# A change to a kernel

A Trainium2 kernel in Tile for eight cores. Each change is traced through the code before it is run; then its result is given, and at the end why.

## The inputs

From the reference program:

~~~python
kernel_name = 'mk_audio_tower_d1_tok_audfeat768_r4_43c7cb'
~~~

The reference program's inputs, by name, type and shape, before any split over the cores:

~~~text
x: bfloat16 [64, 256, 192]
L0_tok_gamma: bfloat16 [192]
L0_tok_beta: bfloat16 [192]
L0_tok_w: bfloat16 [192]
L0_tok_b: bfloat16 [1]
L0_attn_w_key: bfloat16 [512, 192]
L0_attn_w_value: bfloat16 [512, 192]
L0_attn_w_query: bfloat16 [512, 192]
L0_attn_w_gate: bfloat16 [8, 192]
L0_attn_w_out: bfloat16 [192, 512]
L0_ffn_gate_w: bfloat16 [192, 16]
L0_ffn_gate_b: bfloat16 [16]
L0_ffn_bias: bfloat16 [16]
L0_ffn_Wu: bfloat16 [16, 192, 128]
L0_ffn_bu: bfloat16 [16, 128]
L0_ffn_Wg: bfloat16 [16, 192, 128]
L0_ffn_bg: bfloat16 [16, 128]
L0_ffn_Wd: bfloat16 [16, 128, 192]
L0_ffn_bd: bfloat16 [16, 192]
L0_ffn_sWu: bfloat16 [192, 128]
L0_ffn_sbu: bfloat16 [128]
L0_ffn_sWg: bfloat16 [192, 128]
L0_ffn_sbg: bfloat16 [128]
L0_ffn_sWd: bfloat16 [128, 192]
L0_ffn_sbd: bfloat16 [192]
~~~

## The kernel

This version passes the check below.

~~~python
import contextlib
import ml_dtypes
import numpy as np
import concourse.bass as bass
import concourse.tile as tile
from concourse import mybir
F32 = mybir.dt.float32
I32 = mybir.dt.int32
BF = mybir.dt.bfloat16
ALU = mybir.AluOpType
ACTF = mybir.ActivationFunctionType
AX = mybir.AxisListType
PE = mybir.EngineType.PE
SP = mybir.EngineType.SP
DVE = mybir.EngineType.DVE
ACT = mybir.EngineType.Activation
POOL = mybir.EngineType.Pool
NB, D, S = 8, 192, 179
NH, E, HID = 8, 16, 128
DECAY = 0.95
EPS = 1e-5
TINY = -1e-30
NC_ = 6
QC = 4 * S
LAST = S - 160
TN = [128] * 5 + [4 * LAST]
NG = 6
HALF = 7
def input_shard_spec():
    return {}
def _consts():
    p = np.arange(128)
    s = p % 32
    t32 = np.tile(np.arange(32), 4)
    t19 = np.tile(np.arange(LAST), 4)
    hi = np.zeros((128, D))
    hi[np.arange(64), 128 + np.arange(64)] = 1
    hi[64 + np.arange(64), np.arange(64)] = 1
    mask = np.zeros((128, 204))
    mask[:, :128] = np.where(t32[None, :] > s[:, None], DECAY ** t32[None, :], 0.0)
    mask[:, 128:] = np.where(t19[None, :] > s[:, None], DECAY ** t19[None, :], 0.0)
    j = np.arange(256)
    thr = [np.where(j[None, :] < (128 * t + p)[:, None], TINY, 0.0) for t in range(2)]
    hb = [("eye", np.eye(128)), ("thr0", thr[0]), ("thr1", thr[1]),
          ("iota", np.broadcast_to(np.arange(D)[None, :], (128, D)))]
    h2 = [("ihi", hi), ("d32", np.broadcast_to(DECAY ** t32[None, :], (128, 128))),
          ("d19", np.broadcast_to(DECAY ** t19[None, :], (128, 4 * LAST)))]
    f = [("mask", mask), ("cg", np.stack([DECAY ** (-0.5 * (32.0 * c + s + 1.0)) for c in range(NC_)], 1))]
    out = []
    for group, dt in ((hb, ml_dtypes.bfloat16), (h2, ml_dtypes.bfloat16), (f, np.float32)):
        off, cols = {}, 0
        for name, a in group:
            off[name] = (cols, cols + a.shape[1])
            cols += a.shape[1]
        out.append((np.concatenate([a for _, a in group], 1).astype(dt), off))
    code = np.ascontiguousarray(np.broadcast_to((15 - np.arange(E, dtype=np.int32))[None, :], (128, E)))
    return out, code
def kernel(tc: tile.TileContext, ins: dict, outs: list) -> None:
    nc = tc.nc
    V = nc.vector
    A = nc.scalar
    G = nc.gpsimd
    T = nc.tensor
    out = outs[0][:, :, :]
    ins = {k: v[tuple(slice(None) for _ in v.shape)] for k, v in ins.items()}
    x = ins["x"]
    ((c1, o1), (c2, o2), (c3, o3)), code = _consts()
    c1_d = nc.inline_tensor(c1, name="c1_d")
    c2_d = nc.inline_tensor(c2, name="c2_d")
    c3_d = nc.inline_tensor(c3, name="c3_d")
    code_d = nc.inline_tensor(code, name="code_d")
    wt_d = nc.dram_tensor("wt_d", [NG, E, 256], BF)
    with contextlib.ExitStack() as es:
        P1 = es.enter_context(tc.sbuf_pool(name="p1", bufs=1))
        W2 = es.enter_context(tc.sbuf_pool(name="w2", bufs=2))
        W3 = es.enter_context(tc.sbuf_pool(name="w3", bufs=3))
        W6 = es.enter_context(tc.sbuf_pool(name="w6", bufs=11))
        W5 = es.enter_context(tc.sbuf_pool(name="w5", bufs=5))
        W7 = es.enter_context(tc.sbuf_pool(name="w7", bufs=8))
        W4 = es.enter_context(tc.sbuf_pool(name="w4", bufs=4))
        PS = es.enter_context(tc.psum_pool(name="ps", bufs=1))
        def ps(tag, bufs, shape=(128, 512), dt=F32):
            return PS.tile(list(shape), dt, tag=tag, bufs=bufs, name=tag)
        def misc(shape=(128, 512), dt=F32):
            return ps("misc", 3, shape, dt)
        def ubank(shape=(128, 512), dt=F32):
            return ps("u", 2, shape, dt)
        def gbank(shape=(128, 512), dt=F32):
            return ps("g", 2, shape, dt)
        def ybank(shape=(128, 2, D), dt=F32):
            return ps("y", 1, shape, dt)
        x0 = P1.tile([128, 1, 2, 2 * D], BF, name="x0")
        xs = P1.tile([128, NB, 2, 2 * D], BF, name="xs")
        k1 = P1.tile([128, c1.shape[1]], BF, name="k1")
        k2 = P1.tile([128, c2.shape[1]], BF, name="k2")
        k3 = P1.tile([128, c3.shape[1]], F32, name="k3")
        cod = P1.tile([128, E], I32, name="cod")
        C1 = lambda n: k1[:, o1[n][0]:o1[n][1]]
        C2 = lambda n: k2[:, o2[n][0]:o2[n][1]]
        C3 = lambda n: k3[:, o3[n][0]:o3[n][1]]
        eye = C1("eye")
        gb_ = P1.tile([128, 3, D], BF, name="gb_")
        tb = P1.tile([128, 1], BF, name="tb")
        wk = P1.tile([128, 4, 256], BF, name="wk")
        wv = P1.tile([128, 4, 256], BF, name="wv")
        wq = P1.tile([128, 4, D], BF, name="wq")
        wo = P1.tile([128, 2, 512], BF, name="wo")
        wgr = P1.tile([8, 256], BF, name="wgr")
        NE = E + 1
        wul = P1.tile([128, NE, HID], BF, name="wul")
        wgl = P1.tile([128, NE, HID], BF, name="wgl")
        whi = P1.tile([128, NE, HID], BF, name="whi")
        wd = P1.tile([128, NE, D], BF, name="wd")
        brow = P1.tile([64, HID], BF, name="brow")
        bdt = P1.tile([128, D], BF, name="bdt")
        gwl = P1.tile([128, 2, E], BF, name="gwl")
        gbb = P1.tile([128, 2, E], BF, name="gbb")
        gbr = P1.tile([128, E], BF, name="gbr")
        ones = P1.tile([128, 128], BF, name="ones")
        wz = P1.tile([128, 256], BF, name="wz")
        mhalf = P1.tile([128, 2], F32, name="mhalf")
        dmy = P1.tile([128, 1], F32, name="dmy")
        lnT0 = P1.tile([128, 2, D], BF, name="lnT0")
        KV = P1.tile([128, NC_, 2, 2, 256], BF, name="KV")
        order = es.enter_context(contextlib.ExitStack())
        order.enter_context(tc.manual_schedule(engines={PE, DVE, ACT, POOL, SP}))
        V.memset(dmy[:], 0.0)
        V.memset(wgr[:], 0.0)
        V.memset(bdt[:], 0.0)
        V.memset(gwl[:], 0.0)
        V.memset(brow[:], 0.0)
        G.memset(ones[:], 1.0)
        G.memset(gbr[:], 0.0)
        V.memset(lnT0[:, :, S:D], 0.0)
        G.memset(wz[:], 0.0)
        G.memset(mhalf[:], -0.5)
        G.memset(wk[:, :, D:256], 0.0)
        G.memset(wv[:, :, D:256], 0.0)
        G.memset(KV[:, :, :, 0, D:256], 0.0)
        def bcast(nm, n=D):
            return ins[nm].unsqueeze(0).to_broadcast([128, n])
        q = nc.sync
        a_ = nc.scalar
        a_.dma_start(out=x0[:, 0, :, D:2 * D], in_=x[0].rearrange("(t p) d -> p t d", t=2))
        a_.dma_start(out=gb_[:, 0], in_=bcast("L0_tok_gamma"))
        a_.dma_start(out=gb_[:, 1], in_=bcast("L0_tok_w"))
        a_.dma_start(out=gb_[:, 2], in_=bcast("L0_tok_beta"))
        a_.dma_start(out=tb[:], in_=bcast("L0_tok_b", 1))
        A.activation(out=dmy[:], in_=dmy[:], func=ACTF.Silu)
        q.dma_start(out=k1[:], in_=c1_d[:, :])
        pid = nc.sync.partition_id()
        def load_x(b):
            q.dma_start(out=xs[:, b:b + 2, :, D:2 * D].rearrange("p b t d -> p (b t) d"),
                        in_=x[bass.ds(pid * NB + b, 2)].rearrange("b (t p) d -> p (b t) d", t=2))
        q.dma_start(out=wgr[:, 0:D], in_=ins["L0_attn_w_gate"][:, :])
        load_x(0)
        q.dma_start(out=wk[:, :, 0:D], in_=ins["L0_attn_w_key"].rearrange("(a p) d -> p a d", p=128))
        q.dma_start(out=wv[:, :, 0:D], in_=ins["L0_attn_w_value"].rearrange("(a p) d -> p a d", p=128))
        load_x(2)
        q.dma_start(out=wq[:], in_=ins["L0_attn_w_query"].rearrange("(a p) d -> p a d", p=128))
        q.dma_start(out=wo[:, 0], in_=ins["L0_attn_w_out"][0:128])
        q.dma_start(out=wo[0:64, 1], in_=ins["L0_attn_w_out"][128:192])
        q.dma_start(out=k3[:], in_=c3_d[:, :])
        q.dma_start(out=k2[:], in_=c2_d[:, :])
        load_x(4)
        load_x(6)
        q.dma_start(out=gwl[:, 0], in_=ins["L0_ffn_gate_w"][0:128])
        q.dma_start(out=gwl[0:64, 1], in_=ins["L0_ffn_gate_w"][128:192])
        q.dma_start(out=gbr[0:1], in_=ins["L0_ffn_gate_b"].unsqueeze(0))
        q.dma_start(out=gbb[:, 1], in_=bcast("L0_ffn_bias", E))
        q.dma_start(out=cod[:], in_=code_d[:, :])
        q.dma_start(out=brow[0:16], in_=ins["L0_ffn_bu"][:, :])
        q.dma_start(out=brow[16:17], in_=ins["L0_ffn_sbu"].unsqueeze(0))
        q.dma_start(out=brow[32:48], in_=ins["L0_ffn_bg"][:, :])
        q.dma_start(out=brow[48:49], in_=ins["L0_ffn_sbg"].unsqueeze(0))
        q.dma_start(out=bdt[0:16], in_=ins["L0_ffn_bd"][:, :])
        q.dma_start(out=bdt[16:17], in_=ins["L0_ffn_sbd"].unsqueeze(0))
        q.dma_start(out=wul[:, E], in_=ins["L0_ffn_sWu"][0:128])
        q.dma_start(out=wgl[:, E], in_=ins["L0_ffn_sWg"][0:128])
        q.dma_start(out=whi[0:64, E], in_=ins["L0_ffn_sWu"][128:192])
        q.dma_start(out=whi[64:128, E], in_=ins["L0_ffn_sWg"][128:192])
        q.dma_start(out=wd[:, E], in_=ins["L0_ffn_sWd"][:, :])
        for e0, e1 in ((0, 3), (3, E)):
            q.dma_start(out=wul[:, e0:e1], in_=ins["L0_ffn_Wu"][e0:e1, 0:128].rearrange("e d h -> d e h"))
            q.dma_start(out=wgl[:, e0:e1], in_=ins["L0_ffn_Wg"][e0:e1, 0:128].rearrange("e d h -> d e h"))
            q.dma_start(out=whi[0:64, e0:e1], in_=ins["L0_ffn_Wu"][e0:e1, 128:192].rearrange("e d h -> d e h"))
            q.dma_start(out=whi[64:128, e0:e1], in_=ins["L0_ffn_Wg"][e0:e1, 128:192].rearrange("e d h -> d e h"))
            q.dma_start(out=wd[:, e0:e1], in_=ins["L0_ffn_Wd"][e0:e1].rearrange("e h d -> h e d"))
        gw = P1.tile([128, D], F32, name="gw")
        cst = P1.tile([128, 1], F32, name="cst")
        junk0 = P1.tile([128, D], F32, name="junk0")
        eyef = P1.tile([128, 128], F32, name="eyef")
        def lnpart(xt, b, t):
            return xt[:, b, t, 0:D]
        def xpart(xt, b, t):
            return xt[:, b, t, D:2 * D]
        def blk3(xt, b, t, k):
            return xt[:, b, t, 128 * k:128 * k + 128]
        class Stats:
            def __init__(self, xt, b0, nb, nm):
                n2 = nb * 2
                self.xt, self.b0, self.nm = xt, b0, nm
                self.st = P1.tile([128, n2, 6], F32, name=nm + "st")
                self.mv = P1.tile([128, n2, 2], F32, name=nm + "mv")
                self.dc = P1.tile([128, n2], F32, name=nm + "dc")
                self.rs = P1.tile([128, n2], F32, name=nm + "rs")
                self.nmr = P1.tile([128, n2], F32, name=nm + "nmr")
                self.s1 = P1.tile([128, n2], F32, name=nm + "s1")
                self.sc = P1.tile([128, n2], F32, name=nm + "sc")
                self.rk = P1.tile([128, n2], F32, name=nm + "rk")
                self.oh = P1.tile([128, nb, 2, D], BF, name=nm + "oh")
                self.sb = {}
            def bn(self, b):
                for t in range(2):
                    V.bn_stats(out=self.st[:, 2 * b + t], in_=xpart(self.xt, self.b0 + b, t))
            def ag(self, b):
                c2 = slice(2 * b, 2 * b + 2)
                for t in range(2):
                    V.bn_aggr(out=self.mv[:, 2 * b + t], in_=self.st[:, 2 * b + t])
                V.tensor_scalar(out=self.rs[:, c2], in0=self.mv[:, c2, 1], scalar1=EPS, scalar2=None, op0=ALU.add)
                G.tensor_tensor(out=self.rs[:, c2], in0=self.rs[:, c2], in1=mhalf[:], op=ALU.pow)
            def dots(self, b, eng):
                for t in range(2):
                    i = 2 * b + t
                    j = W2.tile([128, D], BF, name="junk")
                    eng.scalar_tensor_tensor(out=j[:], in0=xpart(self.xt, self.b0 + b, t), scalar=self.mv[:, i, 0:1],
                                             in1=gw[:], op0=ALU.subtract, op1=ALU.mult, accum_out=self.dc[:, i:i + 1])
            def score(self, b):
                c2 = slice(2 * b, 2 * b + 2)
                V.tensor_tensor(out=self.s1[:, c2], in0=self.dc[:, c2], in1=self.rs[:, c2], op=ALU.mult)
                V.scalar_tensor_tensor(out=self.nmr[:, c2], in0=self.mv[:, c2, 0], scalar=-1.0, in1=self.rs[:, c2],
                                       op0=ALU.mult, op1=ALU.mult)
                V.tensor_scalar(out=self.sc[:, c2], in0=self.s1[:, c2], scalar1=cst[:], scalar2=None, op0=ALU.add)
            def pe(self, b):
                sb = self.sb[b] = misc((128, 256))
                for t in range(2):
                    i = b * 2 + t
                    T.matmul(sb[:, t * 128:(t + 1) * 128], lhsT=self.sc[:, i:i + 1].to_broadcast([128, 128]),
                             rhs=eyef[:], start=(t == 0), stop=True, skip_group_check=True)
            def ln(self, b, eng=None):
                for t in range(2):
                    i = b * 2 + t
                    o_, i_ = lnpart(self.xt, self.b0 + b, t), xpart(self.xt, self.b0 + b, t)
                    if eng is None:
                        A.activation(out=o_, in_=i_, func=ACTF.Identity, scale=self.rs[:, i:i + 1],
                                     bias=self.nmr[:, i:i + 1])
                    else:
                        eng.tensor_scalar(out=o_, in0=i_, scalar1=self.rs[:, i:i + 1], scalar2=self.nmr[:, i:i + 1],
                                          op0=ALU.mult, op1=ALU.add)
            def rank(self, b):
                for t in range(2):
                    i = b * 2 + t
                    j = W2.tile([128, 256], BF, name="junk2")
                    V.scalar_tensor_tensor(out=j[:], in0=self.sb[b][:], scalar=self.sc[:, i:i + 1], in1=C1("thr%d" % t),
                                           op0=ALU.subtract, op1=ALU.is_gt, accum_out=self.rk[:, i:i + 1])
            def hot(self, b, eng):
                for t in range(2):
                    i = b * 2 + t
                    eng.tensor_scalar(out=self.oh[:, b, t], in0=C1("iota"), scalar1=self.rk[:, i:i + 1], scalar2=None,
                                      op0=ALU.is_equal)
        mps = ybank()
        pa2 = misc()
        def warm(n):
            for _ in range(n):
                T.matmul(pa2[:, 0:256], lhsT=wz[:, 0:128], rhs=wz[:], start=True, stop=True)
        warm(27)
        z = Stats(x0, 0, 1, "z")
        o = Stats(xs, 0, 4, "o")
        w_ = Stats(xs, 4, 4, "w")
        z.bn(0)
        z.ag(0)
        V.tensor_copy(eyef[:], eye)
        wgT = misc((128, 16), BF)
        wgs = P1.tile([128, 16], BF, name="wgs")
        T.transpose(wgT[:, 0:8], wgr[:, 0:128], eye[0:8, 0:8])
        T.transpose(wgT[:, 8:16], wgr[:, 128:256], eye[0:8, 0:8])
        A.copy(wgs[:], wgT[:])
        wge = P1.tile([128, 16, 64], BF, name="wge")
        G.tensor_copy(wge[:], wgs[:].unsqueeze(2).to_broadcast([128, 16, 64]))
        V.tensor_tensor(out=gw[:], in0=gb_[:, 0], in1=gb_[:, 1], op=ALU.mult)
        z.dots(0, V)
        V.scalar_tensor_tensor(out=junk0[:], in0=gb_[:, 2], scalar=1.0, in1=gb_[:, 1], op0=ALU.mult, op1=ALU.mult,
                               accum_out=cst[:])
        V.tensor_tensor(out=cst[:], in0=cst[:], in1=tb[:], op=ALU.add)
        z.score(0)
        z.pe(0)
        z.ln(0, G)
        o.bn(0)
        z.rank(0)
        z.hot(0, V)
        o.ag(0)
        wT = {}
        def turn(nm, w):
            t_ = ubank((128, 2, 512), BF)
            for a in range(4):
                T.transpose(t_[:, 0, a * 128:(a + 1) * 128], w[:, a, 0:128], eye)
                T.transpose(t_[:, 1, a * 128:(a + 1) * 128], w[:, a, 128:256], eye)
            wT[nm] = P1.tile([128, 2, 512], BF, name="wT" + nm)
            A.copy(wT[nm][:], t_[:])
        turn("k", wk)
        turn("v", wv)
        warm(3)
        tp = misc((128, 2, D))
        for blk in range(2):
            for t in range(2):
                T.matmul(tp[:, blk], lhsT=blk3(x0, 0, t, blk), rhs=z.oh[:, 0, t], start=(blk == 0 and t == 0),
                         stop=(t == 1), skip_group_check=True)
        V.tensor_copy(lnT0[:, :, 0:S], tp[:, :, 0:S])
        woT = P1.tile([128, 4, D], BF, name="woT")
        def turn_out(a2):
            t_ = misc((128, 2, 256), BF)
            for a in range(2):
                aa = a2 * 2 + a
                T.transpose(t_[:, a, 0:128], wo[:, 0, aa * 128:(aa + 1) * 128], eye)
                T.transpose(t_[:, a, 128:192], wo[0:64, 1, aa * 128:(aa + 1) * 128], eye[0:64, 0:64])
            A.activation(out=woT[:, 2 * a2:2 * a2 + 2], in_=t_[:, :, 0:D], func=ACTF.Copy, scale=0.05)
        kT0 = P1.tile([128, 4, D], BF, name="kT0")
        vT0 = P1.tile([128, 4, D], BF, name="vT0")
        def kv0(a):
            kv = ubank((128, 2, D))
            zz = gbank((128, D))
            for blk in range(2):
                T.matmul(zz[:], lhsT=wge[:, 8 * blk + 2 * a:8 * blk + 2 * a + 2].rearrange("p a c -> p (a c)"),
                         rhs=lnT0[:, blk], start=(blk == 0), stop=(blk == 1))
            for i, nm in enumerate("kv"):
                for blk in range(2):
                    T.matmul(kv[:, i], lhsT=wT[nm][:, blk, a * 128:(a + 1) * 128], rhs=lnT0[:, blk],
                             start=(i == 0 and blk == 0), stop=(blk == 1), skip_group_check=True)
            th = W2.tile([128, D], F32, name="th0")
            A.activation(out=th[:], in_=zz[:], func=ACTF.Tanh, scale=0.5)
            A.copy(kT0[:, a], kv[:, 0])
            return lambda: V.scalar_tensor_tensor(out=vT0[:, a], in0=th[:], scalar=1.0, in1=kv[:, 1], op0=ALU.add,
                                                  op1=ALU.mult)
        o.dots(0, V)
        warm(6)
        v0 = kv0(0)
        v1 = kv0(1)
        warm(4)
        o.bn(1)
        o.score(0)
        o.pe(0)
        o.ln(0)
        o.ag(1)
        v0()
        v2 = kv0(2)
        o.dots(1, V)
        o.rank(0)
        o.hot(0, G)
        v1()
        warm(6)
        v3 = kv0(3)
        o.score(1)
        o.pe(1)
        turn_out(0)
        warm(4)
        turn_out(1)
        warm(5)
        o.ln(1)
        o.bn(2)
        o.ag(2)
        v2()
        o.dots(2, V)
        v3()
        o.rank(1)
        o.hot(1, G)
        o.score(2)
        o.pe(2)
        o.bn(3)
        o.ag(3)
        o.ln(2, G)
        o.dots(3, V)
        bias = P1.tile([128, 64], F32, name="bias")
        bmin = P1.tile([128, 1], F32, name="bmin")
        bpos = P1.tile([128, E], F32, name="bpos")
        KT = P1.tile([128, NC_, 2, 2, 128], BF, name="KT")
        Mb = P1.tile([128, NC_, 2, D], BF, name="Mb")
        def chunk(c):
            kvs = []
            for hb in range(2):
                kv = (ubank if hb else gbank)((128, 2 * D))
                kvs.append(kv)
                for h4 in range(4):
                    h = hb * 4 + h4
                    r0 = 64 * (h % 2)
                    for i, (l, r) in enumerate([(kT0, wq), (vT0, woT)]):
                        T.matmul(kv[32 * h4:32 * h4 + 32, i * D:(i + 1) * D],
                                 lhsT=l[r0:r0 + 64, h // 2, 32 * c:32 * c + 32], rhs=r[r0:r0 + 64, h // 2],
                                 start=(i == 0), stop=(i == 1), tile_position=(r0, 32 * h4), skip_group_check=True)
            yield
            for hb in range(2):
                A.activation(out=KV[:, c, hb, :, 0:D], in_=kvs[hb][:].rearrange("p (i d) -> p i d", i=2),
                             func=ACTF.Copy, scale=C3("cg")[:, c:c + 1])
            yield
            kt = misc((128, 2, 2, 128), BF)
            for hb in range(2):
                for blk in range(2):
                    T.transpose(kt[:, hb, blk], KV[:, c, hb, 0, 128 * blk:128 * blk + 128], eye)
            if c < NC_ - 1:
                for blk in range(2):
                    for hb in range(2):
                        T.matmul(mps[:, blk], lhsT=KV[:, c, hb, 0, 128 * blk:128 * blk + 128], rhs=KV[:, c, hb, 1, 0:D],
                                 start=(c == 0 and hb == 0 and blk == 0), stop=(hb == 1), skip_group_check=True)
            yield
            A.activation(out=KT[:, c], in_=kt[:], func=ACTF.Copy, scale=float(DECAY ** (32 * c)))
            if c < NC_ - 1:
                A.activation(out=Mb[:, c + 1], in_=mps[:], func=ACTF.Copy, scale=float(DECAY ** (32 * (c + 1))))
            yield
        xTs, xDs = {}, {}
        for g_ in range(NG):
            xTs[g_] = P1.tile([128, 3, 256 if g_ % 3 < 2 else QC - 512], BF, name="xT%d" % g_)
            xDs[g_] = P1.tile([128, 2, 256 if g_ % 3 < 2 else QC - 512], BF, name="xD%d" % g_)
        def gather_mm(qd, pa, k, b4):
            oh = (o, w_)[qd].oh
            for t in range(2):
                T.matmul(pa[:].rearrange("p (c b s) -> p c b s", c=4, b=4)[:, :, b4],
                         lhsT=blk3(xs, qd * 4 + b4, t, k), rhs=oh[:, b4, t, 0:128].rearrange("p (c s) -> p c s", c=4),
                         start=(b4 == 0 and t == 0), stop=(t == 1), skip_group_check=True)
        def decayed(g_, lo):
            n = 256 - lo
            G.tensor_tensor(out=xDs[g_][:, :, lo:256].rearrange("p k (c s) -> p k c s", s=128),
                            in0=xTs[g_][:, 0:2, lo:256].rearrange("p k (c s) -> p k c s", s=128),
                            in1=C2("d32").unsqueeze(1).unsqueeze(1).to_broadcast([128, 2, n // 128, 128]), op=ALU.mult)
        def gather_last(qd, k):
            pb = misc((128, QC - 512))
            oh = (o, w_)[qd].oh
            for b4 in range(4):
                for (a0, n0, n1) in ((b4 * 32, 128, 160), (128 + b4 * LAST, 160, S)):
                    for t in range(2):
                        T.matmul(pb[:, a0:a0 + n1 - n0], lhsT=blk3(xs, qd * 4 + b4, t, k), rhs=oh[:, b4, t, n0:n1],
                                 start=(b4 == 0 and t == 0 and n0 == 128), stop=(t == 1), skip_group_check=True)
            yield
            A.copy(xTs[3 * qd + 2][:, k], pb[:])
            if k < 2:
                G.tensor_tensor(out=xDs[3 * qd + 2][:, k, 0:128], in0=xTs[3 * qd + 2][:, k, 0:128], in1=C2("d32"),
                                op=ALU.mult)
                G.tensor_tensor(out=xDs[3 * qd + 2][:, k, 128:], in0=xTs[3 * qd + 2][:, k, 128:], in1=C2("d19"),
                                op=ALU.mult)
            yield
        def gather1():
            for k in range(3):
                pa = misc()
                for b4 in range(4):
                    gather_mm(1, pa, k, b4)
                yield
                for h in range(2):
                    A.copy(xTs[3 + h][:, k], pa[:, 256 * h:256 * h + 256])
                if k == 2:
                    decayed(3, 128)
                yield
            yield
            decayed(4, 0)
            yield
        grp = {}
        late2 = []
        late = []
        left = []
        mq = []
        def mic(n):
            for _ in range(min(n, len(mq))):
                mq.pop(0)()
        def flush():
            while late:
                late.pop(0)()
        wbfs = [P1.tile([128, 2, 128], BF, name="wbf%d" % i) for i in range(3)]
        for t_ in wbfs:
            G.memset(t_[:], 0.0)
            G.memset(t_[:, :, 16:17], 1.0)
        def front(gi):
            qd, g3 = divmod(gi, 3)
            xT, xD = xTs[gi], xDs[gi]
            ns = [TN[2 * g3], TN[2 * g3 + 1]]
            last = ns[1] != 128
            h1 = W5.tile([128, 2, D], F32, name="h1")
            xtT = W4.tile([128, 2, 256], BF, name="xtT")
            wbf = wbfs[gi % 3]
            mv2 = W2.tile([128, 2, 2], F32, name="mv2")
            st2 = W2.tile([128, 2, 6], F32, name="st2")
            rst = W2.tile([128, 2], F32, name="rst")
            xt = W2.tile([128, 2, 256], BF, name="xt")
            sp = misc((128, 2, 2, 128))
            for j in range(2):
                c = 2 * g3 + j
                for hb in range(2):
                    for blk in range(2):
                        T.matmul(sp[:, j, hb, 0:ns[j]], lhsT=KT[:, c, hb, blk], rhs=xT[:, blk, j * 128:j * 128 + ns[j]],
                                 start=(j == 0 and hb == 0 and blk == 0), stop=(blk == 1), skip_group_check=True)
            yield
            sT = W2.tile([128, 2, 2, 128], BF, name="sT")
            mk = C3("mask")
            if not last:
                V.tensor_tensor(out=sT[:].rearrange("p j h n -> p (j h) n"), in0=sp[:].rearrange("p j h n -> p (j h) n"),
                                in1=mk[:, 0:128].unsqueeze(1).to_broadcast([128, 4, 128]), op=ALU.mult)
            else:
                V.tensor_tensor(out=sT[:, 0], in0=sp[:, 0], in1=mk[:, 0:128].unsqueeze(1).to_broadcast([128, 2, 128]),
                                op=ALU.mult)
                V.tensor_tensor(out=sT[:, 1, :, 0:ns[1]], in0=sp[:, 1, :, 0:ns[1]],
                                in1=mk[:, 128:128 + ns[1]].unsqueeze(1).to_broadcast([128, 2, ns[1]]), op=ALU.mult)
            yield
            hp = misc((128, 2, D))
            for j in range(2):
                c, n = 2 * g3 + j, ns[j]
                cs = slice(j * 128, j * 128 + n)
                o_ = hp[0:n, j]
                mm = [(o_, xT[:, 1, cs], C2("ihi")), (hp[0:n, j, 0:128], xT[:, 0, cs], eye),
                      (hp[0:n, j, 64:192], xT[:, 2, cs], eye)]
                if c > 0:
                    mm += [(o_, xD[:, blk, cs], Mb[:, c, blk]) for blk in range(2)]
                mm += [(o_, sT[:, j, hb, 0:n], KV[:, c, hb, 1, 0:D]) for hb in range(2)]
                for i, (ot, l, r) in enumerate(mm):
                    T.matmul(ot, lhsT=l, rhs=r, start=(i == 0 and j == 0), stop=(i == len(mm) - 1), skip_group_check=True)
            yield
            if last:
                V.memset(mv2[:], 1.0)
                V.memset(h1[:, 1], 0.0)
            if last:
                A.copy(h1[:, 0], hp[:, 0])
                A.copy(h1[0:ns[1], 1], hp[0:ns[1], 1])
            else:
                A.copy(h1[:], hp[:])
            for j in range(2):
                V.bn_stats(out=st2[0:ns[j], j], in_=h1[0:ns[j], j])
            for j in range(2):
                V.bn_aggr(out=mv2[0:ns[j], j], in_=st2[0:ns[j], j])
            V.tensor_scalar(out=rst[:], in0=mv2[:, :, 1], scalar1=EPS, scalar2=None, op0=ALU.add)
            late2.append(lambda: G.tensor_tensor(out=rst[:], in0=rst[:], in1=mhalf[:], op=ALU.pow))
            if gi == 0:
                late2.pop()()
            yield
            yield
            nm2 = W2.tile([128, 2], F32, name="nm2")
            V.scalar_tensor_tensor(out=nm2[:], in0=mv2[:, :, 0], scalar=-1.0, in1=rst[:], op0=ALU.mult, op1=ALU.mult)
            yield
            yield
            for j in range(2):
                A.activation(out=xt[:, j, 0:D], in_=h1[:, j], func=ACTF.Identity, scale=rst[:, j:j + 1],
                             bias=nm2[:, j:j + 1])
            A.copy(xt[:, :, D:256], xt[:, :, 128:D])
            yield
            tp2 = misc((128, 2, 256), BF)
            for j in range(2):
                for blk in range(2):
                    T.transpose(tp2[:, blk, j * 128:(j + 1) * 128], xt[:, j, 128 * blk:128 * blk + 128], eye)
            yield
            A.copy(xtT[:], tp2[:])
            grp[gi] = dict(h1=h1, xtT=xtT, ns=ns, last=last)
            yield
            lgp = misc((128, 2, E))
            for j in range(2):
                for blk in range(2):
                    T.matmul(lgp[:, j], lhsT=xtT[:, blk, j * 128:(j + 1) * 128], rhs=gwl[:, blk],
                             start=(j == 0 and blk == 0), stop=False, skip_group_check=True)
                T.matmul(lgp[:, j], lhsT=ones[:], rhs=gbr[:], start=False, stop=True, skip_group_check=True)
            yield
            r3 = W2.tile([128, 2], F32, name="r3")
            V.tensor_reduce(out=r3[:], in_=lgp[:], axis=AX.X, op=ALU.max, negate=True)
            th = W2.tile([128, 2, E], F32, name="th")
            def tanh():
                for j in range(2):
                    A.activation(out=th[:, j], in_=lgp[:, j], func=ACTF.Tanh, bias=r3[:, j:j + 1])
            late.append(tanh)
            yield
            yield
            lg = W2.tile([128, 2, E], F32, name="lg")
            ex = W2.tile([128, 2, E], F32, name="ex")
            sm = W2.tile([128, 2], F32, name="sm")
            pr = W2.tile([128, 2, E], F32, name="pr")
            s_ = W2.tile([128, 2, E], F32, name="s_")
            gs = W2.tile([128, 2, 8], F32, name="gs")
            m8 = W2.tile([128, 2, 8], F32, name="m8")
            n8 = W2.tile([128, 2, 8], F32, name="n8")
            s2 = s_[:].rearrange("p t (g k) -> p t g k", k=2)
            crow = lambda n: cod[:, 16 - n:16].unsqueeze(1).to_broadcast([128, 2, n])
            def tagged(t_, n):
                V.scalar_tensor_tensor(out=t_[:].bitcast(I32), in0=t_[:].bitcast(I32), scalar=-16, in1=crow(n),
                                       op0=ALU.bitwise_and, op1=ALU.bitwise_or)
            def top(o_, i_):
                for j in range(2):
                    V.max(out=o_[:, j], in_=i_[:, j])
            done = gi
            mq.extend([
                lambda: V.tensor_scalar(out=lg[:], in0=th[:], scalar1=-1.0, scalar2=1.0, op0=ALU.mult, op1=ALU.add),
                lambda: V.reciprocal(lg[:], lg[:]),
                lambda: V.scalar_tensor_tensor(out=ex[:], in0=th[:], scalar=1.0, in1=lg[:], op0=ALU.add, op1=ALU.mult),
                lambda: V.tensor_reduce(out=sm[:], in_=ex[:], axis=AX.X, op=ALU.add),
                lambda: V.reciprocal(sm[:], sm[:]),
                lambda: V.scalar_tensor_tensor(out=pr[:], in0=ex[:], scalar=2.5,
                                               in1=sm[:].unsqueeze(2).to_broadcast([128, 2, E]),
                                               op0=ALU.mult, op1=ALU.mult),
                lambda: V.tensor_tensor(out=s_[:], in0=pr[:], in1=bpos[:].unsqueeze(1).to_broadcast([128, 2, E]),
                                        op=ALU.add),
                lambda: (V.tensor_tensor(out=gs[:], in0=s2[:, :, :, 0], in1=s2[:, :, :, 1], op=ALU.add),
                         tagged(s_, 16)),
                lambda: tagged(gs, 8),
                lambda: top(m8, gs),
                lambda: V.tensor_tensor(out=gs[:], in0=gs[:], in1=m8[:, :, 3:4].to_broadcast([128, 2, 8]), op=ALU.is_ge),
                lambda: V.tensor_tensor(out=s2, in0=s2, in1=gs[:].unsqueeze(3).to_broadcast([128, 2, 8, 2]),
                                        op=ALU.mult),
                lambda: top(n8, s_),
                lambda: V.tensor_tensor(out=s_[:], in0=s_[:], in1=n8[:, :, 3:4].to_broadcast([128, 2, E]), op=ALU.is_ge),
                lambda: V.tensor_tensor(out=wbf[:, :, 0:E], in0=s_[:], in1=pr[:], op=ALU.mult),
                lambda: left.append(done)])
            if gi == 0:
                mic(8)
            yield
            while done not in left:
                mic(1)
            wTt = W3.tile([128, 256], BF, name="wTt")
            wtp = misc((128, 2, 128), BF)
            for j in range(2):
                T.transpose(wtp[:, j], wbf[:, j], eye)
            yield
            A.copy(wTt[:], wtp[:].rearrange("p a b -> p (a b)"))
            wba = W2.tile([128, HALF, 256], BF, name="wba")
            wbb = W2.tile([128, E - HALF, 256], BF, name="wbb")
            nc.sync.dma_start(out=wt_d[gi], in_=wTt[0:E, :])
            grp[gi].update(wT=wTt, wb=lambda e, k: wba[:, e:e + k] if e < HALF else wbb[:, e - HALF:e - HALF + k])
            nc.sync.dma_start(out=wba[:], in_=wt_d[gi, 0:HALF].unsqueeze(0).to_broadcast([128, HALF, 256]))
            nc.sync.dma_start(out=wbb[:], in_=wt_d[gi, HALF:E].unsqueeze(0).to_broadcast([128, E - HALF, 256]))
            yield
        evs = [P1.tile([128, 8, 2 * D], BF, name="ev%d" % i) for i in range(NG - 1)]
        evl = [P1.tile([(128, 80)[i], 8, D], BF, name="evl%d" % i) for i in range(2)]
        cc = es.enter_context(tc.collective(replica_groups=[list(range(8))],
                                            shared_outs=[e_[:] for e_ in evs + evl], sems=NG + 1))
        PAIRS = [(E, 0)] + [(e, e + 1) for e in range(1, 15, 2)] + [(15,)]
        def up(gi, pair):
            d = grp[gi]
            xtT = d["xtT"]
            gn = sum(d["ns"])
            U = ubank((128, 2, 256))
            Gt = gbank((128, 2, 256))
            hi_first = gi * 9 + PAIRS.index(pair) & 1
            def lo():
                for i, e in enumerate(pair):
                    for ps_, w in ((U, wul), (Gt, wgl)):
                        T.matmul(ps_[:, i, 0:gn], lhsT=w[:, e], rhs=xtT[:, 0, 0:gn], start=not hi_first and i == 0,
                                 stop=bool(hi_first), skip_group_check=True)
            def hi():
                for i, e in enumerate(pair):
                    for ps_, r in ((U, 0), (Gt, 64)):
                        T.matmul(ps_[:, i, 0:gn], lhsT=whi[r:r + 64, e], rhs=xtT[r:r + 64, 1, 0:gn],
                                 start=bool(hi_first) and i == 0, stop=not hi_first, skip_group_check=True)
            for part in ((hi, lo) if hi_first else (lo, hi)):
                part()
            yield
            su = W3.tile([128, 2, 256], BF, name="su")
            act = W6.tile([128, 2, 256], BF, name="act")
            for i, e in enumerate(pair):
                A.activation(out=su[:, i, 0:gn], in_=U[:, i, 0:gn], func=ACTF.Silu, bias=bias[:, e:e + 1])
            for i, e in enumerate(pair):
                V.scalar_tensor_tensor(out=act[:, i, 0:gn], in0=Gt[:, i, 0:gn], scalar=bias[:, 32 + e:33 + e],
                                       in1=su[:, i, 0:gn], op0=ALU.add, op1=ALU.mult)
                mic(1)
            yield act
        def weigh(gi, pair, act, on_v):
            d = grp[gi]
            gn = sum(d["ns"])
            aw = W7.tile([128, 2, 256], BF, name="aw")
            i0 = 1 if pair[0] == E else 0
            e, k = pair[i0], len(pair) - i0
            wb = d["wb"](e, k)
            eng = V if on_v or gi == NG - 1 and 12 < pair[0] < E else G
            eng.tensor_tensor(out=aw[:, i0:i0 + k, 0:gn], in0=act[:, i0:i0 + k, 0:gn], in1=wb[:, :, 0:gn], op=ALU.mult)
            return [(e_, act[:, 0] if e_ == E else aw[:, i]) for i, e_ in enumerate(pair)]
        def down(gi, first, res, final):
            d = grp[gi]
            ns = d["ns"]
            if first:
                d["y"] = ybank()
                for j in range(2):
                    T.matmul(d["y"][0:ns[j], j], lhsT=d["wT"][:, j * 128:j * 128 + ns[j]], rhs=bdt[:], start=(j == 0),
                             stop=False, skip_group_check=True)
            y = d["y"]
            for e, a in res:
                for j in range(2):
                    T.matmul(y[0:ns[j], j], lhsT=a[:, j * 128:j * 128 + ns[j]], rhs=wd[:, e], start=False,
                             stop=final, skip_group_check=True)
        def finish(gi):
            d = grp[gi]
            y, ns = d["y"], d["ns"]
            d["yo"] = yo = [W2.tile([128, D], BF, name="yo%d" % j) for j in range(2)] if gi == NG - 1 else \
                W2.tile([128, 2, D], BF, name="yo")
            if d["last"]:
                V.memset(yo[1][:] if gi == NG - 1 else yo[:, 1], 0.0)
                for j in range(2):
                    V.tensor_tensor(out=yo[j][0:ns[j]] if gi == NG - 1 else yo[0:ns[j], j], in0=y[0:ns[j], j],
                                    in1=d["h1"][0:ns[j], j], op=ALU.add)
            else:
                V.tensor_tensor(out=yo[:], in0=y[:], in1=d["h1"][:], op=ALU.add)
        def send(gi):
            yo = grp[gi]["yo"]
            parts = [(evs[gi][:], yo[:].rearrange("p a d -> p (a d)"), gi)] if gi < NG - 1 else \
                [(evl[j][:], yo[j][0:(128, 80)[j]], gi + j) for j in range(2)]
            for ev, src, sm in parts:
                inc = cc.remote_dma_broadcast_einops(ev, src, remote_sem=cc.sems[sm], repeat="R p f -> S p R f")
                cc.wait_inc(cc.sems[sm], inc or 16, acquire=[ev])
        def store(gi):
            if gi < NG - 1:
                for _ in range((4, 3, 3, 2, 0)[gi]):
                    yield
            ns = grp[gi]["ns"]
            qd, g3 = divmod(gi, 3)
            for j in range(2):
                c = 2 * g3 + j
                n4 = ns[j] // 4
                for b4 in range(4):
                    q_ = nc.scalar if gi == NG - 1 and b4 % 2 else nc.sync
                    ev = evs[gi][b4 * n4:(b4 + 1) * n4, :, j * D:(j + 1) * D] if gi < NG - 1 else \
                        evl[j][b4 * n4:(b4 + 1) * n4]
                    q_.dma_start(out=out.rearrange("(r w) s d -> s w r d", r=8)[32 * c:32 * c + n4, qd * 4 + b4], in_=ev)
                    if b4 == 3:
                        yield
        def step(*gens):
            for g_ in gens:
                next(g_, None)
        ck = [chunk(c) for c in range(NC_)]
        F = [front(i) for i in range(NG)]
        warm(4)
        step(ck[0], ck[1], ck[0], ck[1])
        warm(6)
        o.score(3)
        o.rank(2)
        o.pe(3)
        o.ln(3, G)
        step(ck[0], ck[0])
        o.hot(2, V)
        o.rank(3)
        o.hot(3, V)
        pas = [ubank(), gbank(), pa2]
        def gathers(*bs):
            for b4 in bs:
                for k in range(3):
                    gather_mm(0, pas[k], k, b4)
        gathers(0, 1, 2)
        step(ck[1], ck[1])
        w_.bn(0)
        gathers(3)
        V.tensor_copy(xTs[0][:, 0], pas[0][:, 0:256])
        A.copy(xTs[0][:, 1], pas[1][:, 0:256])
        V.tensor_copy(xTs[0][:, 2], pas[2][:, 0:256])
        decayed(0, 128)
        step(F[0])
        warm(7)
        w_.ag(0)
        w_.bn(1)
        A.copy(xTs[1][:, 1], pas[1][:, 256:512])
        step(F[0])
        step(F[0])
        V.tensor_copy(xTs[1][:, 0], pas[0][:, 256:512])
        V.tensor_copy(xTs[1][:, 2], pas[2][:, 256:512])
        step(F[0])
        decayed(1, 0)
        w_.ag(1)
        step(ck[2])
        bT = misc((128, 64), BF)
        T.transpose(bT[:], brow[:], eye[0:64, 0:64])
        warm(14)
        step(F[0], F[0], F[0], F[0])
        w_.dots(0, V)
        V.tensor_copy(bias[:], bT[:])
        V.tensor_scalar(out=gwl[:], in0=gwl[:], scalar1=0.5, scalar2=None, op0=ALU.mult)
        V.tensor_scalar(out=gbr[:], in0=gbr[:], scalar1=0.5, scalar2=None, op0=ALU.mult)
        step(F[0], F[0])
        step(ck[2])
        V.tensor_reduce(out=bmin[:], in_=gbb[:, 1], axis=AX.X, op=ALU.min)
        V.tensor_scalar(out=bpos[:], in0=gbb[:, 1], scalar1=bmin[:], scalar2=2.5, op0=ALU.subtract, op1=ALU.mult)
        w_.bn(2)
        w_.ag(2)
        w_.dots(1, V)
        warm(6)
        step(F[0], F[0])
        flush()
        at = {}
        def plan(slot, gen, bank=True):
            at.setdefault(slot, []).append((gen, bank))
        def fn(a=None, b=None):
            if a:
                a()
            yield
            if b:
                b()
            yield
        def plan_front(i, slots):
            for sl, bank in zip(slots, (1, 1, 0, 0, 1, 1, 0, 1)):
                if sl is not None:
                    plan(sl, F[i], bank)
        plan_front(0, (None,) * 6 + (0, 3))
        plan(0, ck[2])
        plan(0, ck[3], False)
        plan(1, ck[3])
        plan(2, ck[4], False)
        plan(3, ck[4])
        plan(4, ck[5], False)
        plan(5, ck[5])
        plan(2, fn(b=lambda: (w_.dots(2, V), w_.bn(3), w_.ag(3))), False)
        plan(4, fn(b=lambda: w_.dots(3, V)), False)
        for b in range(4):
            plan((0, 2, 4, 5)[b], fn(b=lambda b=b: w_.score(b)), False)
            plan((2, 4, 6, 7)[b], fn(a=lambda b=b: w_.pe(b),
                                     b=lambda b=b: (w_.rank(b), w_.hot(b, V if b == 3 else G), w_.ln(b, G))))
        for k in range(3):
            plan((2, 4, 6)[k], gather_last(0, k))
        plan_front(1, (2, 4, 5, 5, 7, 9, 10, 16))
        plan_front(2, (8, 10, 12, 13, 15, 17, 18, 24))
        g1 = gather1()
        for sl, bank in zip((9, 9, 11, 12), (1, 1, 1, 0)):
            plan(sl, g1, bank)
        for k in range(3):
            plan(13 + 2 * k, gather_last(1, k))
        for i, s0 in ((3, 12), (4, 19), (5, 25)):
            plan_front(i, [s0 + k for k in (0, 2, 4, 5, 7, 9, 10, 16)])
        ready = (6, 20, 28, 32, 39, 45)
        pend_w, pend_d, stores, ends = [], [], [], []
        for sl in range(9 * NG + 6):
            gi, p = divmod(sl, 9)
            todo = at.get(sl, [])
            n, first = -1, []
            while todo and (n + todo[0][1] <= 2):
                n += todo[0][1]
                first.append(todo.pop(0)[0])
            if sl & 1 and gi < NG:
                u_ = up(gi, PAIRS[p])
                next(u_)
            step(*first)
            def rest():
                for g_, _ in todo:
                    step(g_)
                    step(g_)
            def downs():
                while (sl & 1 or gi >= NG) and pend_d and sl - pend_d[0][0] >= (2 if gi < NG else 0):
                    _, g_, p_, res = pend_d.pop(0)
                    down(g_, p_ == 0, res, p_ == 8)
                    if p_ == 8:
                        ends.append(g_)
                        if gi < NG:
                            break
            if sl & 1 == 0:
                step(*first)
                rest()
                downs()
                if gi < NG:
                    u_ = up(gi, PAIRS[p])
                    next(u_)
            if gi < NG:
                pend_w.append((sl, gi, p, next(u_)))
            if sl & 1:
                step(*first)
            flush()
            for k in range(2):
                if pend_w and len(pend_d) < 8 and sl >= ready[pend_w[0][1]]:
                    _, g_, p_, a = pend_w.pop(0)
                    pend_d.append((sl, g_, p_, weigh(g_, PAIRS[p_], a, k == 1 and g_ > 2)))
            late.extend(late2)
            late2.clear()
            flush()
            if sl & 1:
                rest()
                flush()
                mic(3)
                downs()
            for g_ in ends:
                finish(g_)
                send(g_)
                stores.append(store(g_))
            ends = []
            step(*stores)
        for g_ in ends:
            finish(g_)
            send(g_)
            stores.append(store(g_))
        for f in stores:
            for _ in f:
                pass
~~~

## The check

Each version is built for the chip and then run in the instruction-level simulator with its race detector on. The run must end, and the outputs must be finite and agree with the reference within bounds. A version can fail by a data race, a semaphore race, a deadlock, NaN or inf, wrong values, a read of memory that it has not written, or a refusal by the build. The simulator fills memory that was never written with NaN and refuses most reads of bytes that still belong to an earlier tile. Tile gives a tile its slot at its first write; tiles of one tag take their slots in the order in which the code first writes them, while other ready work may be reordered; a deadlock over slots is found when the kernel is built.

## Change 1, to the kernel above

~~~diff
--- before.py
+++ after.py
@@ -74,9 +74,9 @@
         P1 = es.enter_context(tc.sbuf_pool(name="p1", bufs=1))
         W2 = es.enter_context(tc.sbuf_pool(name="w2", bufs=2))
         W3 = es.enter_context(tc.sbuf_pool(name="w3", bufs=3))
-        W6 = es.enter_context(tc.sbuf_pool(name="w6", bufs=11))
+        W6 = es.enter_context(tc.sbuf_pool(name="w6", bufs=12))
         W5 = es.enter_context(tc.sbuf_pool(name="w5", bufs=5))
-        W7 = es.enter_context(tc.sbuf_pool(name="w7", bufs=8))
+        W7 = es.enter_context(tc.sbuf_pool(name="w7", bufs=7))
         W4 = es.enter_context(tc.sbuf_pool(name="w4", bufs=4))
         PS = es.enter_context(tc.psum_pool(name="ps", bufs=1))
         def ps(tag, bufs, shape=(128, 512), dt=F32):
@@ -658,7 +658,7 @@
             i0 = 1 if pair[0] == E else 0
             e, k = pair[i0], len(pair) - i0
             wb = d["wb"](e, k)
-            eng = V if on_v or gi == NG - 1 and 12 < pair[0] < E else G
+            eng = V if on_v or gi == NG - 1 and 10 < pair[0] < E else G
             eng.tensor_tensor(out=aw[:, i0:i0 + k, 0:gn], in0=act[:, i0:i0 + k, 0:gn], in1=wb[:, :, 0:gn], op=ALU.mult)
             return [(e_, act[:, 0] if e_ == E else aw[:, i]) for i, e_ in enumerate(pair)]
         def down(gi, first, res, final):
@@ -791,24 +791,24 @@
         plan(3, ck[4])
         plan(4, ck[5], False)
         plan(5, ck[5])
-        plan(2, fn(b=lambda: (w_.dots(2, V), w_.bn(3), w_.ag(3))), False)
-        plan(4, fn(b=lambda: w_.dots(3, V)), False)
+        plan(3, fn(b=lambda: (w_.dots(2, V), w_.bn(3), w_.ag(3))), False)
+        plan(5, fn(b=lambda: w_.dots(3, V)), False)
         for b in range(4):
-            plan((0, 2, 4, 5)[b], fn(b=lambda b=b: w_.score(b)), False)
-            plan((2, 4, 6, 7)[b], fn(a=lambda b=b: w_.pe(b),
+            plan((0, 2, 5, 7)[b], fn(b=lambda b=b: w_.score(b)), False)
+            plan((2, 4, 7, 9)[b], fn(a=lambda b=b: w_.pe(b),
                                      b=lambda b=b: (w_.rank(b), w_.hot(b, V if b == 3 else G), w_.ln(b, G))))
         for k in range(3):
             plan((2, 4, 6)[k], gather_last(0, k))
-        plan_front(1, (2, 4, 5, 5, 7, 9, 10, 16))
+        plan_front(1, (2, 4, 5, 5, 7, 9, 10, 17))
         plan_front(2, (8, 10, 12, 13, 15, 17, 18, 24))
         g1 = gather1()
-        for sl, bank in zip((9, 9, 11, 12), (1, 1, 1, 0)):
+        for sl, bank in zip((11, 11, 12, 13), (1, 1, 1, 0)):
             plan(sl, g1, bank)
         for k in range(3):
-            plan(13 + 2 * k, gather_last(1, k))
-        for i, s0 in ((3, 12), (4, 19), (5, 25)):
+            plan(14 + 2 * k, gather_last(1, k))
+        for i, s0 in ((3, 13), (4, 19), (5, 25)):
             plan_front(i, [s0 + k for k in (0, 2, 4, 5, 7, 9, 10, 16)])
-        ready = (6, 20, 28, 32, 39, 45)
+        ready = (6, 20, 28, 33, 39, 45)
         pend_w, pend_d, stores, ends = [], [], [], []
         for sl in range(9 * NG + 6):
             gi, p = divmod(sl, 9)
@@ -826,7 +826,7 @@
                     step(g_)
                     step(g_)
             def downs():
-                while (sl & 1 or gi >= NG) and pend_d and sl - pend_d[0][0] >= (2 if gi < NG else 0):
+                while (sl & 1 or sl >= 9 * NG - 4) and pend_d and sl - pend_d[0][0] >= (2 if gi < NG else 0):
                     _, g_, p_, res = pend_d.pop(0)
                     down(g_, p_ == 0, res, p_ == 8)
                     if p_ == 8:
@@ -846,7 +846,7 @@
                 step(*first)
             flush()
             for k in range(2):
-                if pend_w and len(pend_d) < 8 and sl >= ready[pend_w[0][1]]:
+                if pend_w and len(pend_d) < 7 and sl >= ready[pend_w[0][1]]:
                     _, g_, p_, a = pend_w.pop(0)
                     pend_d.append((sl, g_, p_, weigh(g_, PAIRS[p_], a, k == 1 and g_ > 2)))
             late.extend(late2)
~~~

### Trace

1. Diff in order.
 - `W6` (tag `act`) goes from 11 to 12 buffers, `W7` (tag `aw`) from 8 to 7.
 - `weigh`: for group 5, pairs with `10 < pair[0] < E` go to V. This adds (11,12) to (13,14) and (15,).
 - `dots(2)/bn(3)/ag(3)` move from slot 2 to 3, and `dots(3)` from 4 to 5.
 - `score` moves to slots 0,2,5,7, and `pe/rank/hot/ln` to 2,4,7,9 (PSUM tag `misc`).
 - The last pair of steps of front 1 moves from 16 to 17.
 - `gather1` goes to 11,11,12,13, and `gather_last(1,k)` to 14,16,18.
 - Front 3 starts at 13, and `ready[3]` becomes 33.
 - `downs` also runs on even slots from `9 * NG - 4` = 50.
 - The `pend_d` cap becomes 7.

2. Space. `act` and `aw` are both `[128, 2, 256]` BF, 1024 bytes per partition. One buffer is added and one removed, so the total is unchanged. Closed.

3. Moved statistics: does any `w_` read precede its write?
 - b=2: `ag(2)` is in the prologue and `dots(2)` in the second step of slot 3. `score(2)` is in the second step of slot 5, `pe(2)` in the first step of slot 7, and `rank/hot/ln` in its second.
 - b=3: `bn(3), ag(3)` are at 3 and `dots(3)` at 5, where it reads `mv` from `ag(3)`. `score(3)` is at 7, and `pe(3)` and `rank(3)` at 9.
 - b=0 and b=1 keep their slots, and their `dots` are in the prologue.
 - `score(2)` and `dots(3)` share slot 5 but touch different columns.
 Every read follows its write.

4. `gather1`: eight steps. `step(*first)` advances the generator twice per pass at slot 11, since it is listed twice.
 - Slot 11: k=0 matmuls and copies, then k=1 matmuls and copies.
 - Slot 12: k=2, its copies, and `decayed(3, 128)`.
 - Slot 13: the bare yield, then `decayed(4, 0)`.
 The matmuls read `oh` and `lnpart` of all four b4, and the last of those are written at slot 9. Does front 3 start too early at 13? Its first step reads `xT[:, blk, ...]` of `xTs[3]`, complete at 12. Its `hp` at 15 reads `xDs[3][:, :, 128:]`, also from 12. Front 4 starts at 19, and its `hp` at 21 reads `xDs[4]` from 13. Front 5 starts at 25, after `gather_last(1,2)` at 18. Closed.

5. Front 3 runs at 13,15,17,18,20,22,23,29. `front` has 16 yields, two per listed slot.
 - `grp[3]` with `xtT` is set in step 10, slot 20; `up(3, ...)` begins at 27.
 - `wb` and `wT` are set in step 16, slot 29, and `ready[3]` is 33.
 - Front 1 sets them at 17, and `ready[1]` is 20.
 - Front 1's 16 `mq` items arrive at slot 10. At 2 per slot plus 3 on odd slots they drain by slot 14, so the `while done not in left` at 17 ends.
 - The pow in `late2` for front 3 is appended at 15 and flushed at 15; `nm2` reads `rst` at 17.
 Closed.

6. `misc` has 3 PSUM buffers. Banks opened per changed slot:
 - Slot 2: `pe(0)`, `gather_last`, front 1: 3.
 - Slot 3: front 0, `ck[4]`: 2.
 - Slot 4: `pe(1)`, `gather_last`, front 1: 3.
 - Slot 5: `ck[5]`: 1.
 - Slot 7: `pe(2)`, front 1: 2.
 - Slot 9: `pe(3)`, front 1: 2.
 - Slot 11: `gather1`, whose two entries open and empty one bank at a time.
 - Slot 12: 1. Slot 13: front 3 only. Slot 14: 1.
 - Slot 15: fronts 2 and 3: 2.
 - Slot 17: fronts 1 and 2: 2.
 None exceeds 3, and each is read in the slot's second step or by the flush after it.

7. Weigh and down by hand, with entries written group.pair.
 - Slots 0–5 only queue. Slot 6 weighs 0.0, 0.1; slot 7 weighs 0.2, 0.3; slot 8 weighs 0.4, 0.5.
 - Slot 9 weighs 0.6, `pend_d` reaches 7 and weighing stops. `downs` then pops 0.0–0.3, leaving 3.
 - Slot 10 weighs 0.7, 0.8. Slot 13 downs 0.8 and finishes group 0.
 - Group 1 queues from slot 9. At slot 20 the write of 2.2 comes before any weigh, with 1.0–1.8 and 2.0–2.2 live: 12 `act` tiles.
 - Slot 20 weighs 1.0, 1.1. At 21: 1.0 (held, since `act[:, 0]` goes to `down`), 1.2–1.8 and 2.0–2.3, again 12. At 22: 11.
 - Slot 23 weighs 1.6 (cap 7) and downs 1.0–1.3; slot 27 finishes group 1.
 Twelve buffers suffice. The base's 11 against 12 at slot 20 resolves too: the weigh of 1.1 frees a tile on G, an engine not behind the waiting V write.

8. Middle.
 - Slot 28 weighs 2.0, 2.1, with 11 `act` live at the write. Slot 29 also has 11.
 - Slot 32 weighs 2.7, 2.8. Slot 33 weighs 3.0 on G and 3.1 on V, `pend_d` 7, then downs 2.4–2.6.
 - Slot 35 downs 2.7, 2.8 and breaks; `finish(2)` reads y.
 - Slot 36 weighs 3.5, 3.6, reaching 7. Slot 37 weighs none and downs 3.0–3.4, so the single `y` bank is reused after `finish(2)`.
 - Slot 41 finishes group 3. Slot 42 reaches 7, slot 43 drains to 2, slot 47 finishes group 4.
 Does a V `aw` write wait on a later instruction? A weigh runs only with `len(pend_d) < 7`, so at most 7 `aw` tiles are live counting the new one. An eighth needs a `down` already issued on PE. No cycle.

9. Broadcast tiles `wba`/`wbb`, 2 buffers on SP. Group 2's load at 24 reuses group 0's, weighed by 10. Group 3's at 29 follows group 1's last weigh at 24. Group 4's at 35 follows 32. Group 5's at 41 follows 38. SP order against stores: `store(0)` first issues at the end of slot 17, after front 1's loads in the same slot. No later weigh is needed by an SP wait.

10. Tail.
 - Slot 49 leaves 5.3(48), 5.4(49).
 - Slot 50, even: `downs` pops 5.3 (age 2), then 5.5 is produced.
 - Slot 51 pops 5.4, slot 52 pops 5.5, slot 53 pops 5.6.
 - Slot 54 pops 5.7 and 5.8 and appends 5 to `ends`, handled in that slot.
 Is any pair downed before its weigh or out of order? `pend_d` is first in, first out, and `weigh` issued each operand before append. 5.0 opens y with `start=(j == 0)` at 49, after group 4 finished at 47. Closed.

11. V taking (11,12) of group 5: both inputs and the output are SBUF tiles of 128 partitions from partition 0, bf16. The Trainium skill's Vector page warns of two SBUF inputs starting in different quadrants; here both start in quadrant 0. Group 5's `wbb` was loaded at 41, before this weigh at 51. Legal and ordered.

12. Other rotating tiles. `h1` (5): front 5 writes at 27 with 1–4 live, making 5. `wTt` (3): each is read at its group's first down, and the load spacing keeps at most 3. `xtT` (4): front 5 writes at 32 with only 3 and 4 live. `W2` tags of fronts 2 and 3 overlap by at most two.

13. Weighing: no fault remains. The riskiest point is the 12 live `act` tiles at slots 20 and 21, closed by `bufs=12`; next is the `aw` cap, closed by `len(pend_d) < 7` matching `bufs=7`. The moved gathers all follow `hot(3)` at slot 9. The forecast is a pass.

Verdict before the run: it passes the check (chance of passing: 92 in 100).

### Result

The version passed the check.

## Why change 1 passed

A near version deadlocked:

~~~text
concourse.bass_interp.DeadlockException: Deadlock detected!
Tile act_1820 (needed by I-1823, InstTensorScalarPtr from kernel.py::650) is waiting for a slot of tag 'act' (without tag= or offset=, a tile's tag is its name) of pool 'w6' (bufs=11); all of that tag's slots are held by act_1291, act_1407, act_1469, act_1503, act_1558, act_1593, act_1637, act_1660, act_1720, act_1757, act_1786.
Tile g_1877 (needed by I-1879, InstMatmult from kernel.py::640) is waiting for a slot of tag 'g' (without tag= or offset=, a tile's tag is its name) of pool 'ps' (bufs=2); all of that tag's slots are held by g_1795, g_1854.
[cut]
~~~

From that version to this one:

~~~diff
--- before.py
+++ after.py
@@ -75,7 +75,7 @@
         W2 = es.enter_context(tc.sbuf_pool(name="w2", bufs=2))
         W3 = es.enter_context(tc.sbuf_pool(name="w3", bufs=3))
-        W6 = es.enter_context(tc.sbuf_pool(name="w6", bufs=11))
+        W6 = es.enter_context(tc.sbuf_pool(name="w6", bufs=12))
         W5 = es.enter_context(tc.sbuf_pool(name="w5", bufs=5))
-        W7 = es.enter_context(tc.sbuf_pool(name="w7", bufs=8))
+        W7 = es.enter_context(tc.sbuf_pool(name="w7", bufs=7))
         W4 = es.enter_context(tc.sbuf_pool(name="w4", bufs=4))
         PS = es.enter_context(tc.psum_pool(name="ps", bufs=1))
@@ -809,5 +809,5 @@
         for i, s0 in ((3, 13), (4, 19), (5, 25)):
             plan_front(i, [s0 + k for k in (0, 2, 4, 5, 7, 9, 10, 16)])
-        ready = (6, 21, 28, 33, 39, 45)
+        ready = (6, 20, 28, 33, 39, 45)
         pend_w, pend_d, stores, ends = [], [], [], []
         for sl in range(9 * NG + 6):
@@ -847,5 +847,5 @@
             flush()
             for k in range(2):
-                if pend_w and len(pend_d) < 8 and sl >= ready[pend_w[0][1]]:
+                if pend_w and len(pend_d) < 7 and sl >= ready[pend_w[0][1]]:
                     _, g_, p_, a = pend_w.pop(0)
                     pend_d.append((sl, g_, p_, weigh(g_, PAIRS[p_], a, k == 1 and g_ > 2)))
~~~

The tightest place is tag `act` at slots 20 and 21. Slot 20's write of group 2's third tile makes 12 live: nine of group 1 and three of group 2. `bufs=12` holds them. Slot 21's write then takes the slot of group 1's second tile, whose weigh on Pool was issued at slot 20 by `ready[1]` = 20.

The near version had 11 slots and `ready[1]` = 21. Counting ids through the code places act_1786 at slot 20 and act_1820 at slot 21. Slot 21's two weighs free only one tile, since the first pair keeps `act[:, 0]` for `down`. act_1786 takes that one. act_1820 needs slot 22's weigh.

Ahead of that weigh on Pool is front 4's `G.tensor_tensor(... op=ALU.pow)`, flushed from `late2` after slot 21's weighs. It reads `rst`, written on V behind the blocked `act` write. That likely closes the cycle; the message is cut. g_1877 waits in consequence: g_1795 and g_1854 are the `Gt` banks of slots 21 and 22.

The rule rests on the code's per-engine order under `manual_schedule`, and on Tile freeing a slot only after every access to its tile. The starting kernel had 11 slots and the same pow; `ready[1]` = 20 put two more weighs, at slot 21, ahead of it. Each edit alone, on the near version: not run.

On a chip. No chip run of this version is shown, and a pass in the simulator leaves that open.

The trace in hindsight. The forecast was right. Step 7 decided it: 12 live `act` tiles at slots 20 and 21, 11 at 22, against `bufs=12`. Recounted, those numbers hold, as do the weigh and down schedules of steps 8 and 10. Step 7's remark on the starting kernel holds for slot 20, but it does not follow Pool's pow at slot 21, which likely closed the near version's cycle. The pass settles the build-time slot doubts of steps 6, 7, 8, 9 and 12 for this version.

To carry over. When a buffer count or a release slot such as `ready` changes in a manually ordered kernel, count live tiles at each write, then check that the instruction freeing the next slot is not queued behind one that needs the blocked engine.
